# A change to a kernel

A Trainium2 kernel in raw Bass. Each change is traced through the code before it is run; then its result is given, and at the end why.

## The inputs

From the reference program:

~~~python
kernel_name = 'mk_prb_d1_jaxref_r4_b0a03f'
~~~

The reference program's inputs, by name, type and shape:

~~~text
L0_attn_x: float32 [1, 4096, 256]
L0_attn_Wq: float32 [256, 256]
L0_attn_Wk: float32 [256, 256]
L0_attn_Wv: float32 [256, 256]
L0_ffn_gate_w: float32 [8, 256]
L0_ffn_gate_b: float32 [8]
L0_ffn_w1: float32 [8, 256, 352]
L0_ffn_b1: float32 [8, 352]
L0_ffn_w3: float32 [8, 256, 352]
L0_ffn_b3: float32 [8, 352]
L0_ffn_w2: float32 [8, 352, 256]
L0_ffn_b2: float32 [8, 256]
L0_ffn_sw1: float32 [256, 352]
L0_ffn_sb1: float32 [352]
L0_ffn_sw3: float32 [256, 352]
L0_ffn_sb3: float32 [352]
L0_ffn_sw2: float32 [352, 256]
L0_ffn_sb2: float32 [256]
~~~

## The kernel

This version passes the check below. Parts that the changes do not touch are left out, as marked.

~~~python
import concourse.bass as bass
from concourse import mybir
from contextlib import ExitStack
T = 4096
D = 256
H = 16
HD = D // H
E = 8
NS = E + 1
F = 352
P = 128
EPS = 1e-5
NT = T // P
QC = 512
CH = 256
NCH = T // QC
TPC = QC // P
TPU = CH // P
DT = D // P
NJ = 2 * DT
NP_ = 2
SROW = 3 * HD
ROWS = SROW + NP_
SHIFT = 2 * HD
HALF = P // 2
ENERGY_SCALE = 1.0 / 16.0
BOUND_LIMIT = 40.0 * 16.0
SB = 3
NPB = 8
SETTLE = 10
QCH = 4
KB = 4
KTB = NT // KB
GS = 2 * NT
GH = 2 * GS
SWEEPS = 2 * H
VC = HD + 1
VW = 32
FT = [128, 128, 96]
VE = D + E
HEAD0_K = 8 * 16
HEAD_K = 4 * 16
HEAD_Q = 16 * 16
TOP = 2
ST = (TOP * T + E * (CH - 1)) // CH
SH = T // CH
UNITS = SH + ST
SA = 8
SZ = SA + ST
FIRST_VALUES = 12
FIRST_GROUPS = 2 * FIRST_VALUES + 3
UNIT_VALUES = 18
UNIT_GROUPS = 2 * UNIT_VALUES
TANH_AT = 39
JOINS = 5
SCATTERS = 3
LATE_LOADS = {0: 2, 1: 3, 3: 4, 6: 5, 11: 6, 16: 7}
BL = 32
NB_ = QC // BL
ROW_LOADS = 4
W13 = 2 * DT * F
W2C = 3 * D
GB = 3
GATHER_FROM = FIRST_GROUPS + SZ * UNIT_GROUPS + 24
GATHER_STEP = 3
X_LOADS = (0, 4, 8, 16, 24, NT)
WARM = 20
FIRST = NCH // 2
XRING = 4
PAIRS = NT // 2
SIDE_PAIR = 5
LATE_PAIR = 10
INNER = PAIRS - 2
LN_GROUPS = ((0, 4), (4, 8), (8, 12), (12, 16), (16, 24), (24, NT))
LN_LOAD = (0, 1, 2, 2, 3, 4)
def shared(u):
    return u < SA or SZ <= u < UNITS
def routed(u):
    return SA <= u < SZ
def width(u):
    return min(CH, BL * (SZ - u)) if routed(u) else CH
def part_of_tokens(u):
    return u if u < SA else u - ST
def unit_start(u):
    return FIRST_GROUPS + u * UNIT_GROUPS
def shared_loads(u):
    return sum(1 for v in range(u + 1) if shared(v) and v % 2 == u % 2)
def key_job(c):
    return 4 * c if c < FIRST else 4 * FIRST + DT * (c - FIRST)
def query_job(c):
    return 4 * c + DT if c < FIRST else 4 * FIRST + DT * c
def pair_bank(n):
    if n >= INNER:
        return 6
    if n < LATE_PAIR:
        return 0 if n < SIDE_PAIR else 4
    return 2 * ((n - LATE_PAIR) % 3)
def late_bank(m):
    return 2 + m % 3
def score_buffer(turn, g):
    return (turn * GH + g) % SB
def prob_slot(g):
    return g % NPB
def layer_program(nc, x, wqT, wkT, wvT, gT, gate_b, w1, w3, w2, b13, b2, ident, hones, prefix, ones, steps_c, out):
# ... lines 105 to 109 left out
    ALU = mybir.AluOpType
    ACT = mybir.ActivationFunctionType
    AX = mybir.AxisListType.X
    ds = bass.ds
    ctx = ExitStack()
    with ctx:
        def sb(name, shape, dt):
            return ctx.enter_context(nc.sbuf_tensor(name, shape, dt))
        def sem(name):
            return ctx.enter_context(nc.semaphore(name))
        qk_parts = nc.dram_tensor("qk_parts", (NP_, 2 * D, T), f32, kind="Internal").ap()
        qshift_parts = nc.dram_tensor("qshift_parts", (NP_, H, T), f32, kind="Internal").ap()
        xnT_rows = nc.dram_tensor("xnT_rows", (D, T), f32, kind="Internal").ap()
        slot_x = nc.dram_tensor("slot_x", (ST * CH, D), f32, kind="Internal").ap()
        slot_y = nc.dram_tensor("slot_y", (ST * CH, D), f32, kind="Internal").ap()
# ... lines 125 to 158 left out
        with ExitStack() as fallback:
            q_every = fallback.enter_context(nc.sbuf_tensor("q_every", [P, T], f32r))
            q_tile = fallback.enter_context(nc.sbuf_tensor("q_tile", [P, P], f32r))
        with ExitStack() as front:
            first_cols = front.enter_context(nc.sbuf_tensor("first_cols", [P, 3072], f32))
            wqk_lo = front.enter_context(nc.sbuf_tensor("wqk_lo", [P, 2, DT, D], f32r))
            wqk_hi = front.enter_context(nc.sbuf_tensor("wqk_hi", [P, 2, DT, D], f32r))
            wvg_lo = front.enter_context(nc.sbuf_tensor("wvg_lo", [P, DT, VE], f32r))
            wvg_hi = front.enter_context(nc.sbuf_tensor("wvg_hi", [P, DT, VE], f32r))
# ... lines 168 to 171 left out
        with ExitStack() as stage:
            x_parts = stage.enter_context(nc.sbuf_tensor("x_parts", [P, XRING * 2 * DT * QC], f32r))
            part_a = stage.enter_context(nc.sbuf_tensor("part_a", [P, 2 * NP_ * DT * QC], f32))
            x_full = stage.enter_context(nc.sbuf_tensor("x_full", [P, 2 * DT * QC], f32))
            part_q = stage.enter_context(nc.sbuf_tensor("part_q", [P, NP_ * DT * QC], f32))
# ... lines 177 to 195 left out
        sq = pflat[:, 2048:3072].bitcast(bf16).rearrange("p (w i n) -> p w i n", w=2, i=DT)
        wqk = part_q[:, 0:2 * DT * D].rearrange("p (w t n) -> p w t n", w=2, t=DT)
        wvg = part_q[:, 2 * DT * D:2 * DT * D + DT * VE].rearrange("p (t n) -> p t n", t=DT)
        qnorm = pflat[:, 6208:6208 + QC]
        spart = pflat[:, 6720:6720 + NP_ * QC].bitcast(f32r).rearrange("p (s n) -> p s n", s=NP_)
# ... lines 201 to 216 left out
        PS = ctx.enter_context(nc.psum_tensor("PS", [P, 8 * QC], f32))
        def bank(b, n=1):
            return PS[:, b * QC:(b + n) * QC]
# ... lines 220 to 233 left out
        s_sq = sem("s_sq")
        s_res = sem("s_res")
        s_kst = [sem("s_kst0"), sem("s_kst1")]
        s_qst = [sem("s_qst0"), sem("s_qst1")]
        s_qlate = [sem(f"s_qlate{i}") for i in range(NCH - FIRST)]
        s_wh = sem("s_wh")
        s_wl = sem("s_wl")
        s_vwh = sem("s_vwh")
        s_vwl = sem("s_vwl")
        s_xh = sem("s_xh")
        s_xl = sem("s_xl")
# ... lines 245 to 335 left out
        N_CONST = 4
        N_CONST2 = 6
        def stored(c):
            return (c // 2 + 1) * (16 * NP_)
        F_BANK = 6
        O_BANK = 7
        def f_half(w):
            return PS[:, F_BANK * QC + w * CH:F_BANK * QC + (w + 1) * CH]
        q_cols = qk_parts.rearrange("s p (w c i r n) -> s p w c i r n", w=2, c=QCH, i=2, r=2)
        shift_cols = qshift_parts.rearrange("s h (w c i r n) -> s h w c i r n", w=2, c=QCH, i=2, r=2)
        def load_q_rows(queue, h, sweep, landed):
            for r in range(2):
                for i in range(2):
                    dst = q_ring[r * HALF:r * HALF + ROWS, sweep, i * QC:(i + 1) * QC].bitcast(f32)
                    for s in range(2):
                        queue.dma_start(dst[s * HD:(s + 1) * HD], q_cols[s, ds(h * HD, HD), sweep, :, i, r, :]).then_inc(landed, 16)
                    queue.dma_start(dst[SHIFT + NP_:ROWS], q_cols[0, ds(h * HD, HD), sweep, :, i, r, :]).then_inc(landed, 16)
        def load_q_shift(queue, h, sweep, landed):
            for r in range(2):
                for i in range(2):
                    dst = q_ring[r * HALF + SHIFT:r * HALF + SHIFT + NP_, sweep, i * QC:(i + 1) * QC].bitcast(f32)
                    queue.dma_start(dst, shift_cols[:, ds(h, 1), sweep, :, i, r, :].rearrange("s h c n -> (s h) c n")).then_inc(landed, 16)
        def store_shift(queue, half):
            rows = slice(half * HALF, (half + 1) * HALF)
            cols = slice(half * T // 2, (half + 1) * T // 2)
            for s in range(NP_):
                queue.wait_ge(s_s1, NP_ * half + s + 1)
                queue.dma_start(qshift_parts[s, :, cols].rearrange("h (c t) -> c h t", c=FIRST), spart[rows, s, :].bitcast(f32)).then_inc(s_sst[half], 16)
        block = ctx.enter_context(nc.Block())
        @block.sync
        def _(sp):
            def load_x(i):
                lo, hi = X_LOADS[i], X_LOADS[i + 1]
                sp.dma_start(resid[:, lo:hi, :], x_v[:, lo:hi, :]).then_inc(s_x[i], 16)
            load_x(0)
            for w, src in enumerate((wqT, wkT)):
                sp.dma_start(wqk[:, w, :, :], src.rearrange("(t p) n -> p t n", p=P)).then_inc(s_const, 16)
            sp.dma_start(ident_sb[:, :], ident).then_inc(s_const, 16)
            load_x(1)
            sp.dma_start(hones_sb[:, :, :], hones).then_inc(s_const, 16)
            load_x(2)
            sp.dma_start(wvg[:, :, 0:D], wvT.rearrange("(t p) n -> p t n", p=P)).then_inc(s_const2, 16)
            sp.dma_start(wvg[:, :, D:VE], gT.rearrange("(t p) n -> p t n", p=P)).then_inc(s_const2, 16)
            load_x(3)
            load_x(4)
# ... lines 381 to 384 left out
            def load_k_chunk(n):
                for r in range(2):
                    dst = k_stack[r * HALF:r * HALF + ROWS, n * QC:(n + 1) * QC].bitcast(f32)
                    sp.dma_start(dst[0:SHIFT],
                                 qk_parts[0, D:D + HD, n * QC:(n + 1) * QC].unsqueeze(0).to_broadcast([2, HD, QC])).then_inc(s_k[n // 2], 16)
                    sp.dma_start(dst[SHIFT + NP_:ROWS], qk_parts[1, D:D + HD, n * QC:(n + 1) * QC]).then_inc(s_k[n // 2], 16)
            def load_k_rows(h, i):
                cols = slice(i * KTB * P, (i + 1) * KTB * P)
                for r in range(2):
                    dst = k_stack[r * HALF:r * HALF + ROWS, cols].bitcast(f32)
                    sp.dma_start(dst[0:SHIFT],
                                 qk_parts[0, ds(D + h * HD, HD), cols].unsqueeze(0).to_broadcast([2, HD, KTB * P])).then_inc(s_k[i], 16)
                    sp.dma_start(dst[SHIFT + NP_:ROWS], qk_parts[1, ds(D + h * HD, HD), cols]).then_inc(s_k[i], 16)
            x_rows = xnT_rows.rearrange("(t p) n -> p t n", p=P)
            def store_keys(c):
                for s, ready in enumerate((s_hi, s_res)):
                    sp.wait_ge(ready, key_job(c) + DT)
                    sp.dma_start(store_v[s][:, DT:2 * DT, c * QC:(c + 1) * QC], key_part[c % 2][:, s, :, :].bitcast(f32)).then_inc(s_kst[c % 2], 16)
            def store_queries(c):
                for s, ready in enumerate((s_hi, s_res)):
                    sp.wait_ge(ready, query_job(c) + DT)
                    landed = s_qst[c % 2] if c < FIRST else s_qlate[c - FIRST]
                    sp.dma_start(store_v[s][:, 0:DT, c * QC:(c + 1) * QC], query_part[c][:, s, :, :].bitcast(f32)).then_inc(landed, 16)
# ... lines 408 to 454 left out
            def expert_of(u):
                if shared(u):
                    return 0
                if u == SA:
                    sp.wait_ge(s_pos, 2)
                return sp.value_load(tile_slot[0:1, u - SA:u - SA + 1], min_val=1, max_val=E)
            def load_up(u):
                sp.wait_ge(s_w13, u)
                if u >= 2:
                    sp.wait_ge(s_prod, 3 * (u - 1))
                slot = expert_of(u)
                sp.dma_start(w13_raw[:, 0, :, :], w1[ds(slot, 1), :, :].rearrange("e (t p) n -> p (e t) n", p=P)).then_inc(s_w13r, 16)
                sp.dma_start(w13_raw[:, 1, :, :], w3[ds(slot, 1), :, :].rearrange("e (t p) n -> p (e t) n", p=P)).then_inc(s_w13r, 16)
                sp.dma_start(bias_sb[:, u % 2, :], b13[ds(slot, 1), :, :].rearrange("e p n -> (e p) n")).then_inc(s_b[u % 2], 16)
            def load_down(u):
                if u == 0:
                    sp.wait_ge(s_wz, 1)
                else:
                    sp.wait_ge(s_w2, u)
                slot = expert_of(u)
                sp.dma_start(w2_raw[:, 0:2, :], w2[ds(slot, 1), 0:2 * P, :].rearrange("e (t p) n -> p (e t) n", p=P)).then_inc(s_w2r, 16)
                sp.dma_start(w2_raw[0:FT[2], 2, :], w2[ds(slot, 1), 2 * P:F, :].rearrange("e p n -> (e p) n")).then_inc(s_w2r, 16)
                sp.dma_start(w2_raw[FT[2]:FT[2] + 1, 2, :], b2[ds(slot, 1), :]).then_inc(s_w2r, 16)
# ... lines 478 to 486 left out
            def next_queries(h, sweep):
                sp.wait_ge(s_scores, h * GH + (sweep + 1) * GS + sweep * SETTLE)
                load_q_rows(sp, h + 1, sweep, s_q[sweep])
                load_q_shift(sp, h + 1, sweep, s_q[sweep])
            def next_keys(h, i):
                sp.wait_ge(s_scores, h * GH + GS + 2 * KTB * (i + 1) + (SETTLE if i == KB - 1 else 0))
                load_k_rows(h + 1, i)
            def zero_rows(lo, hi):
                for i in range(lo, hi):
                    sp.wait_ge(s_scores, 10 + i)
                    sp.dma_start(slot_x[i * CH:(i + 1) * CH, :].rearrange("(p a) d -> p (a d)", p=P), zeros[:, :]).then_inc(s_zst, 16)
# ... lines 498 to 541 left out
        def _(pe):
# ... lines 543 to 549 left out
            def turn_first():
                for t in range(TPC):
                    pe.wait_ge(s_first, t + 1)
                    for dt in range(DT):
                        last = pe.transpose(bank(dt)[:, t * P:(t + 1) * P], xn[:, 0, t, dt * P:(dt + 1) * P], ident_sb[:, :])
                last.then_inc(s_tr, 1)
                turned[0] += 1
# ... lines 557 to 568 left out
            def first_project(w, i):
                for dt in range(DT):
                    pe.wait_ge(s_xt, dt + 1)
                    cols = xfull[:, 0, dt, :]
                    if w == 0:
                        cols = cols.rearrange("p (t j r) -> p j t r", t=TPC, j=QCH)
                    last = pe.matmul(bank(4 - 2 * w + i), wqk[:, w, dt, i * P:(i + 1) * P], cols, start=(dt == 0), stop=(dt == DT - 1))
                last.then_inc(s_qk, 1)
            def project(c, w, i, b):
                cols = slice(i * P, (i + 1) * P)
                def moving(buf, dt):
                    return buf[:, dt, :] if w else buf[:, dt, :].rearrange("p (t j r) -> p j t r", t=TPC, j=QCH)
                hi, lo = xh[c % XRING], xl[c % XRING]
                for dt in range(DT):
                    pe.wait_ge(s_xh, DT * c + dt + 1)
                    pe.matmul(bank(b), wqk_hi[:, w, dt, cols], moving(hi, dt), start=(dt == 0), stop=False)
                    pe.matmul(bank(b), wqk_lo[:, w, dt, cols], moving(hi, dt), start=False, stop=False)
                pe.wait_ge(s_xl, c + 1)
                for dt in range(DT):
                    last = pe.matmul(bank(b), wqk_hi[:, w, dt, cols], moving(lo, dt), start=False, stop=(dt == DT - 1))
                last.then_inc(s_qk, 1)
            def keys(c, i):
                if c == 1 and i == 0:
                    pe.wait_ge(s_wl, 1)
                pe.wait_ge(s_res, key_job(c - 1) + i + 1)
                project(c, 1, i, 2 + i)
            def queries(c, i):
                pe.wait_ge(s_res, query_job(c - 1) + i + 1)
                project(c, 0, i, 4 + i)
            def late_queries(c, i):
                m = (c - FIRST) * DT + i
                pe.wait_ge(s_res, key_job(NCH - 1) + m + 1 if m < DT else query_job(FIRST) + m - 2)
                if m == 2:
                    pe.wait_ge(s_vc, LATE_PAIR)
                project(c, 0, i, late_bank(m))
            def key_norms(c):
                pe.wait_ge(s_sq, key_job(c) + DT)
                own = slice(P - H - H * c, 2 * P - H - H * c)
                for dt in range(DT):
                    last = pe.matmul(bank(7), hones_b[:, dt, own], sq[:, 1, dt, :],
                                     start=(c == 0 and dt == 0), stop=(c == NCH - 1 and dt == DT - 1))
                last.then_inc(s_nk, 1)
            def query_norms(c):
                pe.wait_ge(s_sq, query_job(c) + DT)
                own = slice(P - H - H * c, 2 * P - H - H * c)
                for dt in range(DT):
                    last = pe.matmul(bank(6 if c < FIRST else 5), hones_b[:, dt, own], sq[:, 0, dt, :],
                                     start=(c % FIRST == 0 and dt == 0), stop=(c % FIRST == FIRST - 1 and dt == DT - 1))
                last.then_inc(s_nq, 1)
            def value_rows(n):
                if n == 0:
                    pe.wait_ge(s_vwl, 1)
                if n < SIDE_PAIR or n == LATE_PAIR:
                    pe.wait_ge(s_xt, DT * turned[0])
# ... lines 623 to 635 left out
                for i in range(2):
                    c, t = (2 * n + i) // TPC, (2 * n + i) % TPC
                    rows = slice(t * P, (t + 1) * P)
                    for dt in range(DT):
                        dst = bank(pair_bank(n) + i)[:, 0:VE]
                        pe.matmul(dst, xh[c % XRING][:, dt, rows], wvg_hi[:, dt, :], start=(dt == 0), stop=False)
                        pe.matmul(dst, xh[c % XRING][:, dt, rows], wvg_lo[:, dt, :], start=False, stop=False)
                        last = pe.matmul(dst, xl[c % XRING][:, dt, rows], wvg_hi[:, dt, :], start=False, stop=(dt == DT - 1))
                last.then_inc(s_v, 1)
                paired[0] = n + 1
# ... lines 646 to 751 left out
            def up(u, j, w):
                n = 0
                for dt in range(DT):
                    for a, b in ((w13_hi, x_hi), (w13_hi, x_lo), (w13_lo, x_hi)):
                        last = pe.matmul(f_half(w)[0:FT[j], 0:width(u)], a[u % 2][:, w, dt, j * P:j * P + FT[j]],
                                         b[:, dt * CH:dt * CH + width(u)], start=(n == 0), stop=(n == 3 * DT - 1))
                        n += 1
                return last
# ... lines 760 to 795 left out
            def next_scores(count):
                for n in range(issued[0], issued[0] + count):
                    if n < SB:
                        pe.wait_ge(s_vc, INNER)
                    if n >= SB:
                        pe.wait_ge(s_exp, n - SB + 1)
                        issued[2] = max(issued[2], n - SB + 1)
                    if n < H * GH:
                        scores(n // GH, n // GH, n % GH)
                issued[0] += count
            def next_values(count):
                for m in range(issued[1], issued[1] + count):
                    if issued[2] < 2 * m + 2:
                        pe.wait_ge(s_exp, 2 * m + 2)
                        issued[2] = 2 * m + 2
                    values(m // GS, m // NT % 2, m % NT)
                issued[1] += count
            def count_choices():
                pe.wait_ge(s_prod, 2)
                pe.wait_ge(s_mask, 1)
                cm = chosen[:, :, :].rearrange("p t e -> p (t e)")
                pe.matmul(bank(F_BANK)[:, 0:NT * E], prefix_sb[:, :], cm, start=True, stop=True)
                pe.matmul(bank(F_BANK)[:, NT * E:2 * NT * E], ones_sb[:, :], cm, start=True, stop=True).then_inc(s_pre, 1)
            def unit(u):
                next_scores(2)
                up_both(u, 0)
                next_scores(2)
                next_values(2)
                next_scores(3)
                up_both(u, 1)
                next_scores(2)
                next_values(2)
                next_scores(3)
                next_values(2)
                next_scores(3)
                next_values(2)
                next_scores(3)
                if u == 0:
                    count_choices()
                down_tile(u - 1, 0)
                down_tile(u - 1, 1)
                next_scores(3)
                next_values(2)
                next_scores(3)
                next_values(2)
                next_scores(3)
                up_both(u, 2)
                next_scores(2)
                next_values(2)
                next_scores(3)
                next_values(2)
                next_scores(3)
                next_values(2)
                next_scores(1)
            next_scores(SB)
            value_rows(INNER)
            next_scores(2)
            value_rows(INNER + 1)
            next_scores(2)
            pe.wait_ge(s_vin, 2)
            next_values(1)
            for n in range(2):
                next_scores(1)
                next_values(1)
            while issued[1] < FIRST_VALUES:
                next_scores(2)
                next_values(1)
            for u in range(UNITS):
                unit(u)
            for n in range(6):
                next_scores(2)
                next_values(1)
            down_tile(UNITS - 1, 0)
            down_tile(UNITS - 1, 1)
            while issued[1] < SWEEPS * NT:
                next_scores(2)
                next_values(1)
        @block.scalar
        def _(act):
            def root(g):
                lo, hi = LN_GROUPS[g]
                act.wait_ge(s_var, g + 1)
                nc.scalar.activation(ln_t[:, 1, lo:hi], ln_t[:, 0, lo:hi], ACT.Sqrt).then_inc(s_std, 1)
            def take_tokens(c):
                act.wait_ge(s_tr, c + 1)
                if c >= 2:
                    act.wait_ge(s_xd[c % 2], 16 * (c // 2))
                    act.wait_ge(s_xl, c - 1)
                for dt in range(DT):
                    nc.scalar.activation(xh[c % XRING][:, dt, :], bank(dt), ACT.Copy).then_inc(s_xh, 1)
                    nc.scalar.activation(xfull[:, c % 2, dt, :], bank(dt), ACT.Copy).then_inc(s_xt, 1)
            def take_first():
                act.wait_ge(s_tr, 1)
                for dt in range(DT):
                    nc.scalar.activation(xfull[:, 0, dt, :], bank(dt), ACT.Copy).then_inc(s_xt, 1)
                for dt in range(DT):
                    nc.scalar.activation(xh[0][:, dt, :], bank(dt), ACT.Copy).then_inc(s_xh, 1)
            def split_keys(c, i):
                if i == 0 and c >= 2:
                    act.wait_ge(s_kst[c % 2], stored(c - 2))
                if i == 0 and c:
                    act.wait_ge(s_nk, c)
                b = 2 + i
                act.wait_ge(s_qk, key_job(c) + i + 1)
                nc.scalar.activation(key_part[c % 2][:, 0, i, :], bank(b), ACT.Copy).then_inc(s_hi, 1)
                nc.scalar.activation(sq[:, 1, i, :], bank(b), ACT.Square).then_inc(s_sq, 1)
            def split_queries(c, i):
                if i == 0 and 2 <= c < 6:
                    act.wait_ge(s_qst[c % 2], stored(c - 2))
                if i == 0 and c == 6:
                    act.wait_ge(s_kst[1], stored(7))
                if i == 0 and c == 7:
                    act.wait_ge(s_kst[0], stored(6))
                if i == 0 and c:
                    act.wait_ge(s_nq, c)
                b = 4 + i if c < FIRST else late_bank((c - FIRST) * DT + i)
                act.wait_ge(s_qk, query_job(c) + i + 1)
                nc.scalar.activation(query_part[c][:, 0, i, :], bank(b), ACT.Copy).then_inc(s_hi, 1)
                nc.scalar.activation(sq[:, 0, i, :], bank(b), ACT.Square).then_inc(s_sq, 1)
            def keep_values(n):
                if n == 12:
                    act.wait_ge(s_qlate[0], 16 * NP_)
                act.wait_ge(s_v, n + 1)
                src = bank(pair_bank(n), 2).rearrange("p (i n) -> p i n", i=2)
                nc.scalar.activation(v_all[:, 2 * n:2 * n + 2, :], src[:, :, 0:VE], ACT.Copy).then_inc(s_vc, 1)
            root(0)
            take_first()
            root(1)
            act.wait_ge(s_const, 16 * N_CONST)
            nc.scalar.activation(wqk_hi[:, :, :, :], wqk, ACT.Copy).then_inc(s_wh, 1)
            split_keys(0, 0)
            split_keys(0, 1)
            take_tokens(1)
            split_queries(0, 0)
            split_queries(0, 1)
            root(2)
            act.wait_ge(s_const2, 16 * N_CONST2)
            nc.scalar.activation(wvg_hi[:, :, :], wvg, ACT.Copy).then_inc(s_vwh, 1)
            for c in range(1, FIRST):
                split_keys(c, 0)
                if c == 3:
                    root(4)
                split_keys(c, 1)
                if c > 1:
                    keep_values(2 * c - 3)
                split_queries(c, 0)
                take_tokens(c + 1)
                split_queries(c, 1)
                if c == 1:
                    root(3)
                keep_values(2 * c - 2)
            for c in range(FIRST, NCH):
                split_keys(c, 0)
                if c < NCH - 1:
                    take_tokens(c + 1)
                if c == FIRST:
                    keep_values(5)
                split_keys(c, 1)
                if c == FIRST:
                    root(5)
                    act.wait_ge(s_nq, FIRST)
                    nc.scalar.activation(qnorm[0:HALF, :], bank(6)[0:HALF, :], ACT.Sqrt).then_inc(s_qn, 1)
                keep_values(c + 2)
            split_queries(4, 0)
            split_queries(4, 1)
            split_queries(5, 0)
            split_queries(5, 1)
            act.wait_ge(s_kb, 1)
            nc.scalar.activation(kmax[:, 1:2], bank(7)[:, P:P + 1], ACT.Sqrt).then_inc(s_kroot, 1)
            split_queries(6, 0)
            split_queries(6, 1)
            split_queries(7, 0)
            split_queries(7, 1)
            keep_values(10)
            act.wait_ge(s_nq, NCH)
            nc.scalar.activation(qnorm[HALF:P, :], bank(5)[HALF:P, :], ACT.Sqrt).then_inc(s_qn, 1)
            nc.scalar.activation(rec[0:1, 0:1], ident_sb[0:1, 0:1], ACT.Exp)
            for n in range(11, INNER):
                keep_values(n)
            def tanh(u):
                act.wait_ge(s_prod, 3 * u + 3)
                if u:
                    act.wait_ge(s_hlo, u)
                nc.scalar.activation(hid[:, :, 0:width(u)], prod[u % 2][:, :, 0:width(u)], ACT.Tanh).then_inc(s_tanh, 1)
            for h in range(H):
                for g in range(GH):
                    if h == 0 and g == 5:
                        act.wait_ge(s_v, PAIRS)
                    if h == 0 and g == 6:
                        for half in range(2):
                            act.wait_ge(s_sst[half], 16 * NP_)
                    if h == 0 and g == 8:
                        act.wait_ge(s_lg_m, 1)
                        nc.scalar.activation(sc, bi, ACT.Exp).then_inc(s_lg_e, 1)
                    act.wait_ge(s_scores, h * GH + (g + 1))
                    nc.scalar.activation(probs[:, prob_slot(g), :], bank(2 * score_buffer(h, g), 2), ACT.Exp,
                                         scale=ENERGY_SCALE).then_inc(s_exp, 1)
                    u, place = divmod(h * GH + g - FIRST_GROUPS - TANH_AT, UNIT_GROUPS)
                    if place == 0 and 0 <= u < UNITS:
                        tanh(u)
            act.wait_ge(s_resid, SH + SWEEPS)
            for c in range(NCH - 2, NCH):
                nc.scalar.dma_start(out_v[:, c * TPC:(c + 1) * TPC, D - HD:D], resid[:, c * TPC:(c + 1) * TPC, D - HD:D]).then_inc(s_out, 16)
        @block.gpsimd
        def _(pool):
            nc.gpsimd.memset(hones_b[:, :, :], 0.0).then_inc(s_hb, 1)
            pool.wait_ge(s_xn, NCH - 1)
            nc.gpsimd.memset(v_head[:, :, :], 0.0).then_inc(s_ones, 1)
            pool.wait_ge(s_ones, 1)
            for r in range(2):
                nc.gpsimd.memset(k_stack[r * HALF + SHIFT:r * HALF + SHIFT + NP_, :].bitcast(f32), 1.0).then_inc(s_kone, 1)
                pool.wait_ge(s_kone, r + 1)
            nc.gpsimd.memset(v_head[:, :, HD:HD + 1], 1.0).then_inc(s_ones, 1)
            pool.wait_ge(s_ones, 2)
            for half in range(2):
                pool.wait_ge(s_qst[half], stored(FIRST - 2 + half))
            load_q_rows(nc.gpsimd, 0, 0, s_qfirst)
            store_shift(nc.gpsimd, 0)
            pool.wait_ge(s_sst[0], 16 * NP_)
            load_q_shift(nc.gpsimd, 0, 0, s_qfirst)
            pool.wait_ge(s_qlate[1], 16 * NP_)
            nc.gpsimd.memset(w2_raw[FT[2]:P, 2, :], 0.0).then_inc(s_wz, 1)
            pool.wait_ge(s_wz, 1)
            nc.gpsimd.memset(zeros[:, :], 0.0).then_inc(s_zero, 1)
            pool.wait_ge(s_zero, 1)
            def load_shared(u):
                if u >= 2:
                    pool.wait_ge(s_xboth, u - 1)
                nc.gpsimd.dma_start(slot_in[:, u % 2, :].rearrange("p (t n) -> p t n", t=DT),
                                    xnT_rows[:, part_of_tokens(u) * CH:(part_of_tokens(u) + 1) * CH].rearrange("(t p) n -> p t n", p=P)).then_inc(s_xin[u % 2], 16)
            def row_load(u):
                if u >= 2:
                    pool.wait_ge(s_scat[u % 2], 16 * TPU * TOP * (u // 2))
                rows = y_sb[:, u % 2, :].rearrange("p (t d) -> p t d", t=TPU)
                nc.gpsimd.dma_start(rows, x[0, u * CH:(u + 1) * CH, :].rearrange("(t p) d -> p t d", p=P)).then_inc(s_xs[u % 2], 16)
            def scatter(u):
                pool.wait_ge(s_scores, unit_start(1 + u // SCATTERS) + 4 + 10 * (u % SCATTERS))
                rows = y_sb[:, u % 2, :].rearrange("p (t d) -> p t d", t=TPU)
                pool.wait_ge(s_xs[u % 2], 16 * (u // 2 + 1))
                for t in range(TPU):
                    tile = u * TPU + t
                    last = nc.gpsimd.tensor_scalar(rows[:, t, :], rows[:, t, :], mv[:, tile, 0:1], rstd[:, tile:tile + 1],
                                                   ALU.subtract, ALU.mult)
                last.then_inc(s_xrow, 1)
                pool.wait_ge(s_xrow, u + 1)
                for t in range(TPU):
                    for k in range(TOP):
                        nc.gpsimd.indirect_dma_start(
                            out=slot_x, out_offset=bass.IndirectOffsetOnAxis(ap=pos[:, u * TPU + t, k:k + 1], axis=0),
                            in_=rows[:, t, :], in_offset=None).then_inc(s_scat[u % 2], 16)
                        if t == 0 and k == 0 and u + 1 < SH:
                            row_load(u + 1)
            def store_y(u):
                pool.wait_ge(s_yc, u + 1)
                nc.gpsimd.dma_start(slot_y[(u - SA) * CH:(u - SA + 1) * CH, :].rearrange("(t p) d -> p t d", p=P),
                                    y_sb[:, u % 2, :].rearrange("p (t d) -> p t d", t=TPU)).then_inc(s_yst[u % 2], 16)
            for half in range(2):
                pool.wait_ge(s_xd[half], 16 * FIRST)
            load_shared(0)
            load_shared(1)
            for u in range(SZ + 1):
                if u + 2 < SA or u + 2 in (SZ, SZ + 1):
                    load_shared(u + 2)
                if u == 0:
                    pool.wait_ge(s_pos, 1)
                    row_load(0)
                    pool.wait_ge(s_zst, 16 * ST)
                for v in range(SCATTERS * u, min(SCATTERS * (u + 1), SH)):
                    scatter(v)
                if routed(u - 1):
                    store_y(u - 1)
            pool.wait_ge(s_yst[0], 16 * ((ST + 1) // 2))
            pool.wait_ge(s_yst[1], 16 * (ST // 2))
            for c in range(NT):
                b = c % GB
                if c in LATE_LOADS:
                    load_shared(SZ + LATE_LOADS[c])
                if c >= GB:
                    pool.wait_ge(s_used, c - GB + 1)
                for k in range(TOP):
                    pool.wait_ge(s_scores, GATHER_FROM + GATHER_STEP * (TOP * c + k))
                    nc.gpsimd.indirect_dma_start(
                        out=got[b][:, k, :], out_offset=None, in_=slot_y,
                        in_offset=bass.IndirectOffsetOnAxis(ap=pos[:, c, k:k + 1], axis=0)).then_inc(s_got[b], 16)
        @block.vector
        def _(dve):
            steps = [0]
            def link(ins):
                steps[0] += 1
                ins.then_inc(s_dve, 1)
                dve.wait_ge(s_dve, steps[0])
            V = nc.vector
            V.memset(o_t[:, :, :], 0.0).then_inc(s_warm, 1)
            def variances(g):
                lo, hi = LN_GROUPS[g]
                dve.wait_ge(s_x[LN_LOAD[g]], 16)
                for t in range(lo, hi):
                    last = V.bn_stats(stats[:, t, :], resid[:, t, :])
                link(last)
                for t in range(lo, hi):
                    last = V.bn_aggr(mv[:, t, :], stats[:, t, :])
                link(last)
                V.tensor_scalar(ln_t[:, 0, lo:hi], mv[:, lo:hi, 1], EPS, None, ALU.add).then_inc(s_var, 1)
            def deviations(g):
                lo, hi = LN_GROUPS[g]
                dve.wait_ge(s_var, g + 1)
                dve.wait_ge(s_std, g + 1)
                link(V.reciprocal(rstd[:, lo:hi], ln_t[:, 1, lo:hi]))
                link(V.tensor_tensor(ln_t[:, 2, lo:hi], rstd[:, lo:hi], rstd[:, lo:hi], ALU.mult))
                link(V.tensor_tensor(ln_t[:, 2, lo:hi], ln_t[:, 2, lo:hi], ln_t[:, 0, lo:hi], ALU.mult))
                link(V.tensor_scalar(ln_t[:, 2, lo:hi], ln_t[:, 2, lo:hi], -0.5, 1.5, ALU.mult, ALU.add))
                link(V.tensor_tensor(rstd[:, lo:hi], rstd[:, lo:hi], ln_t[:, 2, lo:hi], ALU.mult))
            def normalise(c):
                if c >= 2:
                    dve.wait_ge(s_tr, c - 1)
                for t in range(TPC):
                    tile = c * TPC + t
                    last = V.tensor_scalar(xn[:, c % 2, t, :], resid[:, tile, :], mv[:, tile, 0:1], rstd[:, tile:tile + 1],
                                           ALU.subtract, ALU.mult)
                    if c == 0:
                        last.then_inc(s_first, 1)
                if c:
                    last.then_inc(s_xn, 1)
            def tokens_low(c):
                for dt in range(DT):
                    dve.wait_ge(s_xt, DT * c + dt + 1)
                    dve.wait_ge(s_xh, DT * c + dt + 1)
                    last = V.tensor_tensor(xl[c % XRING][:, dt, :], xfull[:, c % 2, dt, :], xh[c % XRING][:, dt, :].bitcast(f32), ALU.subtract)
                last.then_inc(s_xl, 1)
            def key_rest(c, i):
                dve.wait_ge(s_sq, key_job(c) + i + 1)
                buf = key_part[c % 2]
                V.tensor_tensor(buf[:, 1, i, :], bank(2 + i), buf[:, 0, i, :].bitcast(f32), ALU.subtract).then_inc(s_res, 1)
            def query_rest(c, i):
                dve.wait_ge(s_sq, query_job(c) + i + 1)
                buf = query_part[c]
                b = 4 + i if c < FIRST else late_bank((c - FIRST) * DT + i)
                V.tensor_tensor(buf[:, 1, i, :], bank(b), buf[:, 0, i, :].bitcast(f32), ALU.subtract).then_inc(s_res, 1)
            variances(0)
            deviations(0)
            normalise(0)
            dve.wait_ge(s_const, 16 * N_CONST)
            dve.wait_ge(s_hb, 1)
            V.tensor_copy(hones_b[:, :, P - H:P], hones_sb[:, :, :]).then_inc(s_hb, 1)
            variances(1)
            deviations(1)
            normalise(1)
            key_rest(0, 0)
            dve.wait_ge(s_wh, 1)
            V.tensor_tensor(wqk_lo[:, :, :, :], wqk, wqk_hi[:, :, :, :].bitcast(f32), ALU.subtract).then_inc(s_wl, 1)
            tokens_low(0)
            key_rest(0, 1)
            tokens_low(1)
            query_rest(0, 0)
            query_rest(0, 1)
            variances(2)
            deviations(2)
            normalise(2)
            dve.wait_ge(s_vwh, 1)
            V.tensor_tensor(wvg_lo[:, :, :], wvg, wvg_hi[:, :, :].bitcast(f32), ALU.subtract).then_inc(s_vwl, 1)
            for c in range(1, FIRST):
                key_rest(c, 0)
                if c == 3:
                    deviations(4)
                    normalise(4)
                key_rest(c, 1)
                if c == 1:
                    variances(3)
                query_rest(c, 0)
                tokens_low(c + 1)
                query_rest(c, 1)
                if c == 1:
                    deviations(3)
                    normalise(3)
                if c == 2:
                    variances(4)
                if c == 3:
                    normalise(5)
                    variances(5)
            for c in range(FIRST, NCH):
                key_rest(c, 0)
                if c < NCH - 1:
                    tokens_low(c + 1)
                key_rest(c, 1)
                if c == FIRST:
                    deviations(5)
                if c < NCH - 2:
                    normalise(c + 2)
            dve.wait_ge(s_nk, NCH)
            V.reduce_max(kmax[:, 0:1], bank(7), axis=AX).then_inc(s_mk, 1)
            query_rest(4, 0)
            dve.wait_ge(s_kt, 1)
            link(V.reduce_max(krow[0:1, P:P + H], bank(7)[0:1, 0:P].rearrange("p (c h) -> p h c", h=H), axis=AX))
            V.tensor_copy(krow[0:1, 0:P].rearrange("p (c h) -> p c h", h=H),
                          krow[0:1, P:P + H].unsqueeze(1).to_broadcast([1, NCH, H])).then_inc(s_krow, 1)
            query_rest(4, 1)
            query_rest(5, 0)
            query_rest(5, 1)
            dve.wait_ge(s_kroot, 1)
            link(V.tensor_scalar(kmax[:, 2:3], kmax[:, 1:2], -1.0, None, ALU.mult))
            def shift_rows(half):
                rows = slice(half * HALF, (half + 1) * HALF)
                dve.wait_ge(s_qn, half + 1)
                V.tensor_scalar(spart[rows, 0, :], qnorm[rows, :], kmax[rows, 2:3], None, ALU.mult).then_inc(s_s1, 1)
                dve.wait_ge(s_s1, NP_ * half + 1)
                V.scalar_tensor_tensor(spart[rows, 1, :], qnorm[rows, :], kmax[rows, 2:3], spart[rows, 0, :].bitcast(f32),
                                       ALU.mult, ALU.subtract).then_inc(s_s1, 1)
            shift_rows(0)
            query_rest(6, 0)
            query_rest(6, 1)
            query_rest(7, 0)
            query_rest(7, 1)
            dve.wait_ge(s_qn, 2)
            link(V.reduce_max(qbound[:, 0:1], qnorm, axis=AX))
            V.tensor_tensor(qbound[:, 1:2], qbound[:, 0:1], kmax[:, 1:2], ALU.mult).then_inc(s_gcol, 1)
            dve.wait_ge(s_grow, 1)
            link(V.reduce_max(flag_f[0:1, 0:1], bank(6)[0:1, 0:P], axis=AX))
            link(V.tensor_scalar(flag_f[0:1, 1:2], flag_f[0:1, 0:1], BOUND_LIMIT, None, ALU.is_le))
            link(V.tensor_scalar(flag_f[0:1, 2:3], flag_f[0:1, 1:2], -1.0, 1.0, ALU.mult, ALU.add))
            V.tensor_copy(flag_i[0:1, 0:1], flag_f[0:1, 2:3]).then_inc(s_flag, 1)
            shift_rows(1)
            dve.wait_ge(s_flag, 1)
            flag = dve.value_load(flag_i[0:1, 0:1], min_val=0, max_val=1)
            with dve.If(flag):
                dve.wait_ge(s_tr, NCH)
                dve.wait_ge(s_nk, NCH)
                dve.wait_ge(s_kst[1], stored(NCH - 1))
                for c in range(FIRST, NCH):
                    dve.wait_ge(s_qlate[c - FIRST], 16 * NP_)
                V.memset(q_every[SHIFT:SHIFT + NP_, :].bitcast(f32), 0.0).then_inc(s_qzero, 1)
                with dve.Fori(0, H) as h:
                    with dve.Fori(0, NT) as t:
                        dve.wait_ge(s_qzero, 1)
                        dve.wait_ge(s_gload, h * 64 + 64)
                        V.tensor_copy(q_tile[0:ROWS, :], q_every[0:ROWS, ds(t * P, P)].bitcast(f32)).then_inc(s_gq, 1)
                        for half in range(2):
                            dve.wait_ge(s_gs, h * (2 * NT) + t * 2 + (half + 1))
                            V.reduce_max(gmax[:, half:half + 1], bank(4 * half, 4), axis=AX).then_inc(s_gr, 1)
                        dve.wait_ge(s_gr, h * (2 * NT) + t * 2 + 2)
                        V.tensor_scalar(nmax[:, ds(t, 1), ds(h, 1)].rearrange("p a b -> p (a b)"), gmax[:, 0:1],
                                        gmax[:, 1:2], -1.0, ALU.max, ALU.mult).then_inc(s_loop, 1)
                        dve.wait_ge(s_loop, h * NT + t + 1)
                for half in range(2):
                    dve.wait_ge(s_sst[half], 16 * NP_)
                dve.wait_ge(s_gt, 1)
                for n in range(NCH):
                    if n:
                        dve.wait_ge(s_gst, 16 * n)
                    V.tensor_copy(spart[0:H, 0, :], PS[0:H, n * QC:(n + 1) * QC]).then_inc(s_gc, 1)
                    dve.wait_ge(s_gc, n + 1)
                    V.tensor_tensor(spart[0:H, 1, :], PS[0:H, n * QC:(n + 1) * QC], spart[0:H, 0, :].bitcast(f32), ALU.subtract).then_inc(s_shift, 1)
            def copy_v(h, i):
                tiles = slice(i * KTB, (i + 1) * KTB)
                V.tensor_copy(v_head[:, tiles, 0:HD], v_all[:, tiles, ds(h * HD, HD)]).then_inc(s_vh, 1)
            dve.wait_ge(s_ones, 2)
            def keep_inner(n):
                dve.wait_ge(s_v, n + 1)
                src = bank(pair_bank(n), 2).rearrange("p (i n) -> p i n", i=2)
                V.tensor_copy(v_all[:, 2 * n:2 * n + 2, :], src[:, :, 0:VE]).then_inc(s_vin, 1)
            for i in range(KB - 1):
                dve.wait_ge(s_vc, (i + 1) * (KTB // 2))
                copy_v(0, i)
            dve.wait_ge(s_qlate[0], 16 * NP_)
            keep_inner(INNER)
            keep_inner(INNER + 1)
            dve.wait_ge(s_vc, INNER)
            dve.wait_ge(s_vin, 2)
            copy_v(0, KB - 1)
            def bc(ap):
                return ap.unsqueeze(2).to_broadcast([P, NT, E])
            def over_tokens(ap):
                return ap.unsqueeze(1).to_broadcast([P, NT, E])
            lg = v_all[:, :, D:VE]
            down = over_tokens(steps_sb[:, 0:E])
            dve.wait_ge(s_kst[1], stored(NCH - 1))
            for c in (6, 7):
                dve.wait_ge(s_qlate[c - FIRST], 16 * NP_)
            for half in range(2):
                dve.wait_ge(s_xd[half], 16 * FIRST)
            link(V.reduce_max(rs[:, 0, :], lg, axis=AX))
            V.tensor_tensor(bi, lg, bc(rs[:, 0, :]), ALU.subtract).then_inc(s_lg_m, 1)
            dve.wait_ge(s_lg_e, 1)
            link(V.reduce_sum(rs[:, 0, :], sc, axis=AX))
            link(V.reciprocal(rs[:, 1, :], rs[:, 0, :]))
            link(V.tensor_tensor(sc, sc, bc(rs[:, 1, :]), ALU.mult))
            link(V.tensor_tensor(bi, sc, over_tokens(gb_sb[:, :]), ALU.add))
            for k, oh in enumerate((oh1, oh2)):
                link(V.reduce_max(rs[:, 0, :], bi, axis=AX))
                link(V.tensor_tensor(t1, bi, bc(rs[:, 0, :]), ALU.is_equal))
                link(V.tensor_tensor(t1, t1, down, ALU.mult))
                link(V.reduce_max(rs[:, 1, :], t1, axis=AX))
                link(V.tensor_tensor(oh, down, bc(rs[:, 1, :]), ALU.is_equal))
                if k == 0:
                    link(V.scalar_tensor_tensor(bi, oh, -3.0e38, bi, ALU.mult, ALU.add))
            V.tensor_tensor(chosen[:, :, :], oh1, oh2, ALU.add).then_inc(s_mask, 1)
            for k, oh in enumerate((oh1, oh2)):
                link(V.tensor_tensor(t1, sc, oh, ALU.mult))
                link(V.reduce_sum(weight[:, :, k], t1, axis=AX))
            def places():
                cnt, full, end, over, start, key, rank, rest, jump = (sizes[:, i, :] for i in range(9))
                for e in range(E):
                    last = V.tensor_tensor_scan(cum[:, :, e], ones_sb[:, 0:NT], ranks[:, 1, :, e], 0.0, ALU.mult, ALU.add)
                link(last)
                link(V.tensor_copy(cnt, cum[:, NT - 1, :]))
                def tiles_above(lo, dst):
                    link(V.tensor_scalar(over, cnt, -float(lo), None, ALU.add))
                    link(V.tensor_tensor(cmp_sz[:, :, :], over.unsqueeze(2).to_broadcast([P, E, E]),
                                         steps_sb[:, E:2 * E].unsqueeze(1).to_broadcast([P, E, E]), ALU.is_gt))
                    link(V.reduce_sum(dst, cmp_sz[:, :, :], axis=AX))
                tiles_above(CH - 0.5, full)
                tiles_above(E * CH + CH - 0.5, end)
                link(V.tensor_tensor(full, full, end, ALU.add))
                link(V.tensor_tensor_scan(end, ones_sb[:, 0:E], full, 0.0, ALU.mult, ALU.add))
                link(V.tensor_tensor(start, end, full, ALU.subtract))
                link(V.tensor_scalar(rest, full, float(CH), None, ALU.mult))
                link(V.tensor_tensor(key, cnt, rest, ALU.subtract))
                link(V.scalar_tensor_tensor(key, key, 2.0 * E, steps_sb[:, 0:E], ALU.mult, ALU.add))
                link(V.tensor_tensor(cmp_sz[:, :, :], key.unsqueeze(1).to_broadcast([P, E, E]),
                                     key.unsqueeze(2).to_broadcast([P, E, E]), ALU.is_gt))
                link(V.reduce_sum(rank, cmp_sz[:, :, :], axis=AX))
                link(V.tensor_scalar(rank, rank, end[:, E - 1:E], None, ALU.add))
                link(V.tensor_tensor(jump, rank, end, ALU.subtract))
                link(V.tensor_scalar(jump, jump, float(CH), None, ALU.mult))
                link(V.tensor_scalar(start, start, float(CH), None, ALU.mult))
                link(V.tensor_tensor(at, cum, ranks[:, 1, :, :], ALU.subtract))
                link(V.tensor_tensor(at, at, ranks[:, 0, :, :], ALU.add))
                link(V.tensor_tensor(t1, at, over_tokens(rest), ALU.is_ge))
# ... lines 1323 to 1340 left out
            def resid_written(ins):
                changed[0] += 1
                ins.then_inc(s_resid, 1)
            def take_output(n):
                dve.wait_ge(s_pv, n + 1)
                V.transpose(o_t[:, :, :].rearrange("p b d -> p (b d)"), bank(O_BANK)).then_inc(s_osb, 1)
# ... lines 1347 to 1358 left out
            def next_v(h, i):
                if i < KB - 1:
                    dve.wait_ge(s_pvb, h * (KB - 1) + (i + 1))
                else:
                    dve.wait_ge(s_pv, h * 2 + 2)
                copy_v(h + 1, i)
            def gate(u, j):
                if j == 0:
                    dve.wait_ge(s_b[u % 2], (u // 2) * 16 + 16)
                dve.wait_ge(s_ab, 3 * u + j + 1)
                V.tensor_scalar(gate_in[0:FT[j], 0:width(u)], f_half(0)[0:FT[j], 0:width(u)], bias_sb[0:FT[j], u % 2, j:j + 1], 0.5,
                                ALU.add, ALU.mult).then_inc(s_gin, 1)
            def product(u, j):
                dve.wait_ge(s_gin, 3 * u + j + 1)
                V.scalar_tensor_tensor(prod[u % 2][0:FT[j], j, 0:width(u)], f_half(1)[0:FT[j], 0:width(u)], bias_sb[0:FT[j], u % 2, 3 + j:4 + j],
                                       gate_in[0:FT[j], 0:width(u)], ALU.add, ALU.mult).then_inc(s_prod, 1)
            def hidden(u):
                dve.wait_ge(s_tanh, u + 1)
                V.scalar_tensor_tensor(hid[:, :, 0:width(u)], hid[:, :, 0:width(u)], 1.0, prod[u % 2][:, :, 0:width(u)], ALU.add, ALU.mult).then_inc(s_hid, 1)
            def hidden_hi(u):
                dve.wait_ge(s_hid, u + 1)
                own = slice(0, width(u))
                V.tensor_copy(hid_hi[:, 0:2, own], hid[:, 0:2, own])
                V.tensor_copy(hid_hi[0:FT[2], 2, own], hid[0:FT[2], 2, own]).then_inc(s_hhi, 1)
            def hidden_lo(u):
                dve.wait_ge(s_hhi, u + 1)
                own = slice(0, width(u))
                V.tensor_tensor(hid_lo[:, 0:2, own], hid[:, 0:2, own], hid_hi[:, 0:2, own].bitcast(f32), ALU.subtract)
                V.tensor_tensor(hid_lo[0:FT[2], 2, own], hid[0:FT[2], 2, own], hid_hi[0:FT[2], 2, own].bitcast(f32),
                                ALU.subtract).then_inc(s_hlo, 1)
            def up_hi(u):
                dve.wait_ge(s_w13r, 32 * (u + 1))
                V.tensor_copy(w13_hi[u % 2][:, :, :, :], w13_raw[:, :, :, :]).then_inc(s_w13h, 1)
            def up_lo(u):
                dve.wait_ge(s_w13h, u + 1)
                V.tensor_tensor(w13_lo[u % 2][:, :, :, :], w13_raw[:, :, :, :], w13_hi[u % 2][:, :, :, :].bitcast(f32), ALU.subtract).then_inc(s_w13, 1)
            def down_hi(u):
                dve.wait_ge(s_w2r, 48 * (u + 1))
                V.tensor_copy(w2_hi[:, :, :], w2_raw[:, :, :]).then_inc(s_w2h, 1)
            def down_lo(u):
                dve.wait_ge(s_w2h, u + 1)
                V.tensor_tensor(w2_lo[:, :, :], w2_raw[:, :, :], w2_hi[:, :, :].bitcast(f32), ALU.subtract).then_inc(s_w2, 1)
            def turn_tokens(u):
                dve.wait_ge(s_slots[u % 2], 16 * ROW_LOADS * ((u - SA) // 2 + 1))
                V.transpose(x_t[:, :], slot_in[:, u % 2, :]).then_inc(s_tt, 1)
            def tokens_hi(u):
                if shared(u):
                    dve.wait_ge(s_xin[u % 2], 16 * shared_loads(u))
                else:
                    dve.wait_ge(s_tt, u - SA + 1)
                dve.wait_ge(s_ab, 3 * u)
                V.tensor_copy(x_hi[:, :], slot_in[:, u % 2, :] if shared(u) else x_t[:, :]).then_inc(s_xhi, 1)
            def tokens_lo(u):
                dve.wait_ge(s_xhi, u + 1)
                V.tensor_tensor(x_lo[:, :], slot_in[:, u % 2, :] if shared(u) else x_t[:, :], x_hi[:, :].bitcast(f32),
                                ALU.subtract).then_inc(s_xboth, 1)
            def keep(u):
                dve.wait_ge(s_y, u + 1)
# ... lines 1417 to 1449 left out
            def join(u, count):
                for n in range(count if u >= SZ + 2 else 0):
                    if joined[0] < NT:
                        combine()
# ... lines 1454 to 1516 left out
def kernel(**inputs):
# ... lines 1518 to 1522 left out
    def columns(shared, routed):
        b = np.concatenate([shared[None], routed], 0)
        full = np.zeros((NS, 3 * P), b.dtype)
        full[:, :F] = b
        return full.reshape(NS, 3, P).transpose(0, 2, 1)
    def slots(shared, routed):
        return np.concatenate([shared[None], routed], 0)
# ... lines 1530 to 1544 left out
    aps = [nc.dram_tensor("in_" + n, v.shape, mb.dt.from_np(v.dtype), kind="ExternalInput").ap() for n, v in arrays.items()]
    out = nc.dram_tensor("out_0", (1, T, D), mb.dt.float32, kind="ExternalOutput").ap()
# ... lines 1547 to 1550 left out
~~~

## The check

Each version is built for the chip and then run in the instruction-level simulator with its race detector on. The run must end, and the outputs must be finite and agree with the reference within bounds. A version can fail by a data race, a semaphore race, a deadlock, NaN or inf, wrong values, a read of memory that it has not written, or a refusal by the build. The simulator fills memory that was never written with NaN and refuses most reads of bytes that still belong to an earlier tile.

## Change 1, to the kernel above

~~~diff
--- before.py
+++ after.py
@@ -933,16 +933,14 @@
             nc.scalar.activation(wvg_hi[:, :, :], wvg, ACT.Copy).then_inc(s_vwh, 1)
             for c in range(1, FIRST):
                 split_keys(c, 0)
-                if c == 3:
-                    root(4)
                 split_keys(c, 1)
                 if c > 1:
                     keep_values(2 * c - 3)
                 split_queries(c, 0)
                 take_tokens(c + 1)
                 split_queries(c, 1)
-                if c == 1:
-                    root(3)
+                if c < FIRST:
+                    root(c + 2)
                 keep_values(2 * c - 2)
             for c in range(FIRST, NCH):
                 split_keys(c, 0)
@@ -952,7 +950,6 @@
                     keep_values(5)
                 split_keys(c, 1)
                 if c == FIRST:
-                    root(5)
                     act.wait_ge(s_nq, FIRST)
                     nc.scalar.activation(qnorm[0:HALF, :], bank(6)[0:HALF, :], ACT.Sqrt).then_inc(s_qn, 1)
                 keep_values(c + 2)
@@ -999,6 +996,10 @@
         @block.gpsimd
         def _(pool):
             nc.gpsimd.memset(hones_b[:, :, :], 0.0).then_inc(s_hb, 1)
+            pool.wait_ge(s_wh, 1)
+            nc.gpsimd.tensor_tensor(wqk_lo[:, :, :, :], wqk, wqk_hi[:, :, :, :].bitcast(f32), ALU.subtract).then_inc(s_wl, 1)
+            pool.wait_ge(s_vwh, 1)
+            nc.gpsimd.tensor_tensor(wvg_lo[:, :, :], wvg, wvg_hi[:, :, :].bitcast(f32), ALU.subtract).then_inc(s_vwl, 1)
             pool.wait_ge(s_xn, NCH - 1)
             nc.gpsimd.memset(v_head[:, :, :], 0.0).then_inc(s_ones, 1)
             pool.wait_ge(s_ones, 1)
@@ -1141,26 +1142,23 @@
             deviations(1)
             normalise(1)
             key_rest(0, 0)
-            dve.wait_ge(s_wh, 1)
-            V.tensor_tensor(wqk_lo[:, :, :, :], wqk, wqk_hi[:, :, :, :].bitcast(f32), ALU.subtract).then_inc(s_wl, 1)
             tokens_low(0)
             key_rest(0, 1)
             tokens_low(1)
             query_rest(0, 0)
+            variances(2)
             query_rest(0, 1)
-            variances(2)
             deviations(2)
             normalise(2)
-            dve.wait_ge(s_vwh, 1)
-            V.tensor_tensor(wvg_lo[:, :, :], wvg, wvg_hi[:, :, :].bitcast(f32), ALU.subtract).then_inc(s_vwl, 1)
             for c in range(1, FIRST):
                 key_rest(c, 0)
-                if c == 3:
-                    deviations(4)
-                    normalise(4)
                 key_rest(c, 1)
                 if c == 1:
                     variances(3)
+                if c == 2:
+                    variances(4)
+                if c == 3:
+                    normalise(5)
                 query_rest(c, 0)
                 tokens_low(c + 1)
                 query_rest(c, 1)
@@ -1168,17 +1166,16 @@
                     deviations(3)
                     normalise(3)
                 if c == 2:
-                    variances(4)
+                    deviations(4)
+                    normalise(4)
+                    variances(5)
                 if c == 3:
-                    normalise(5)
-                    variances(5)
+                    deviations(5)
             for c in range(FIRST, NCH):
                 key_rest(c, 0)
                 if c < NCH - 1:
                     tokens_low(c + 1)
                 key_rest(c, 1)
-                if c == FIRST:
-                    deviations(5)
                 if c < NCH - 2:
                     normalise(c + 2)
             dve.wait_ge(s_nk, NCH)
~~~

### Trace

**Step 1. The diff, hunk by hunk.**
- ACT loop over c = 1..3: `root(4)` leaves the middle of c = 3, and `root(c + 2)` now runs after `split_queries(c, 1)` (ln_t, s_var, s_std).
- ACT second loop: `root(5)` leaves c = FIRST = 4.
- Pool: after the `hones_b` memset come a wait on s_wh and the `wqk_lo` subtraction (inc s_wl), then a wait on s_vwh and the `wvg_lo` subtraction (inc s_vwl).
- DVE prologue: both subtractions and their waits leave, and `variances(2)` moves ahead of `query_rest(0, 1)`.
- DVE c = 1..3: `variances(4)`, `deviations(4)`, `normalise(4)` and `variances(5)` fall in c = 2, `normalise(5)` and `deviations(5)` in c = 3.
- DVE second loop: `deviations(5)` leaves c = 4.

**Step 2. Do the ACT and DVE layer-norm orders still meet?** `root(g)` waits `s_var >= g + 1`, and `deviations(g)` waits `s_std >= g + 1`.
- g = 2: `variances(2)` raises s_var to 3 after `query_rest(0,0)`. ACT reaches `root(2)` after `split_queries(0,1)`, which does not depend on `deviations(2)`.
- c = 1: `variances(3)` follows `key_rest(1,1)`. ACT issues `root(3)` after `split_queries(1,1)` and s_std becomes 4. DVE needs it only after `query_rest(1,1)`.
- c = 2: `variances(4)` gives s_var 5, `root(4)` gives s_std 5, then `deviations(4)`, `normalise(4)`, and `variances(5)` gives 6.
- c = 3: `root(5)` needs s_var 6, produced by DVE at the end of c = 2 after `root(4)`, which ACT has already passed. `deviations(5)` comes after `query_rest(3,1)`.

`if c < FIRST` is always true here, so roots 3, 4, 5 are each issued once and in order. There is no cycle.

**Step 3. Are the normalise inputs ready?** Group 4 is tiles 16..23, which are chunks 4 and 5. `normalise(4)` and `normalise(5)` both follow `deviations(4)`, whose last instruction is linked to a wait. Chunks 6 and 7 use group 5 (tiles 24..31), completed by `deviations(5)` at c = 3, ahead of `normalise(6)` at c = 4. The DMA waits `s_x[LN_LOAD[g]]` remain inside `variances`.

**Step 4. Is xn overwritten too early?** `normalise(4)` waits s_tr >= 3, `normalise(5)` s_tr >= 4. DVE has already passed `tokens_low(3)`, which needs `take_tokens(3)` and therefore s_tr >= 4. Both waits hold without new work from PE. The s_xn increments still run through chunks 1..7 in order, so Pool's `s_xn, NCH - 1` = 7 is reachable.

**Step 5. Can Pool run the new subtractions?** Operands are SBUF tensors: `wqk` and `wvg` are views of `part_q`, and the others are f32r SBUF tensors. None is in PSUM. The Trainium skill allows `tensor_tensor` on GPSIMD and forbids it PSUM. It does not say anything about f32r outputs from Pool. All operands span 128 partitions, and no Pool instruction here reads what the preceding one wrote, so the core-to-core hazard does not arise.

**Step 6. Are the weights loaded before Pool reads them?** ACT waits `s_const, 16 * N_CONST` before `wqk_hi` and `s_const2, 16 * N_CONST2` before `wvg_hi`. The increments of s_wh and s_vwh sit on those copies, so Pool inherits the load order. Readers of the lows are PE: `keys(1,0)` waits s_wl, and `value_rows(0)` waits s_vwl. Read-after-write closes.

**Step 7. Who overwrites the bytes Pool reads?** `part_q` has NP_*DT*QC = 2048 columns. `wqk` takes 0..1023. `wvg` starts at 2*DT*D = 1024 and takes DT*VE = 2*264 = 528, up to 1551. Exactly one [P, 2, 2, 512] part buffer fits in `part_q`: s = 0 is columns 0..1023, s = 1 is 1024..2047.

The lines that map the part buffers are left out. The printed code narrows it. A chunk-0 buffer is excluded: `key_rest(0,0)` and `query_rest(0,0)` in the passing DVE order precede the `wvg_lo` read, and would have destroyed columns 1024..1535. Reuse is by c % 2 (`s_qst[c % 2]`, `s_kst[c % 2]`), so a part buffer here is the odd one, first written in c = 1. By its name and size `part_q` is the odd query buffer. If it were instead the odd key buffer, the first write would come earlier still.

**Step 8. Is the wqk half protected?** ACT writes columns 0..511 in `split_queries(1,0)` after `s_qk >= query_job(1) + 1`. PE reaches that increment after `keys(1,0)`, which waited `s_wl, 1`. Pool's read of `wqk` is therefore complete. The same chain covers `split_keys(1,0)`. This half closes.

**Step 9. Is the wvg half protected?** DVE `query_rest(1,0)` writes `buf[:, 1, 0, :]`, columns 1024..1535, after `s_sq >= query_job(1) + 1`. Before the change DVE itself read `wvg` earlier in its FIFO. Now only an s_vwl path could order it, and the printed wait on s_vwl is in `value_rows(0)`.

Could `value_rows(0)` precede `queries(1,0)` on PE? ACT runs `split_queries(1,0)`, `take_tokens(2)`, `split_queries(1,1)`, `keep_values(0)`. Pair 0 and the transposes share banks 0 and 1. If `value_rows(0)` came before chunk 2's transposes, those would need pair 0 evacuated first, yet ACT wants `take_tokens(2)` before `keep_values(0)`. So chunk 2 is turned first, turned[0] is 3, and `value_rows(0)` waits s_xt >= 6. That comes from `take_tokens(2)`, after `split_queries(1,0)`, which needs `queries(1,0)`. Hence `queries(1,0)` always precedes `value_rows(0)`.

The chain into `query_rest(1,0)` thus carries s_wl but not s_vwl. ACT waits on neither, and s_vwh only precedes Pool's read. Pool's `wvg` read and DVE's write to the same columns are unordered. For the odd key buffer, `key_rest(1,0)` has the same gap.

**Step 10. Remaining places.** Later reuse of `wqk_lo` and `wvg_lo` goes through PE's reads, which follow s_wl and s_vwl. The delayed Pool memsets keep their s_ones and s_kone counts.

**Step 11. Weighing.** The layer-norm reordering holds. The moved `wvg_lo` subtraction lost DVE's own order (its `s_dve` waits in `variances(3)`) that kept `query_rest(1,0)` behind it, and no printed semaphore replaces it. A race detector should report this even if Pool usually finishes first. The residual doubt is the unprinted buffer mapping and any unprinted s_vwl wait. The forecast is a data race on `part_q`.

Verdict before the run: it fails with a data race (chance of passing: 12 in 100).

### Result

The version failed with a data race.

~~~text
RaceCondition: Single-core race (core 0)
WRITE(part_q) without proper synchronization with prior op READ(part_q) which is Pool instruction #8, but this WRITE is only synchronized with Pool instructions through #7.
Prior Instruction I-22591 :  PL TensorTensor wait:S[s_vwh]>=1 out=[dt.float32r@wvg_lo_set:[[528, 128], [1, 528]]] in=[dt.float32@part_q_set+1024:[[2048, 128], [1, 528]], dt.float32@wvg_hi_set:[[528, 128], [1, 528]]] op=AluOpType.subtract  update:S[s_vwl]++1
Current Instruction I-23458 : DVE TensorTensor wait:S[s_sq]>=7 out=[dt.float32r@part_q_set+1024:[[2048, 128], [1, 512]]] in=[dt.float32@PS_set+2048:[[4096, 128], [1, 512]], dt.float32@part_q_set:[[2048, 128], [1, 512]]] op=AluOpType.subtract  update:S[s_res]++1
~~~

## Trying a fix

Step 9 found this fault. The prior read is Pool's `wvg_lo` subtraction over `part_q` columns 1024..1551. The current write is DVE's `query_rest(1, 0)` over 1024..1535, waiting only `s_sq` >= 7. A wait on `s_vwl` before that write has to replace the lost DVE order.

~~~diff
--- before.py
+++ after.py
@@ -1129,4 +1129,6 @@
                 V.tensor_tensor(buf[:, 1, i, :], bank(2 + i), buf[:, 0, i, :].bitcast(f32), ALU.subtract).then_inc(s_res, 1)
             def query_rest(c, i):
+                if c == 1 and i == 0:
+                    dve.wait_ge(s_vwl, 1)
                 dve.wait_ge(s_sq, query_job(c) + i + 1)
                 buf = query_part[c]
~~~

The increment of `s_vwl` sits on Pool's reading instruction, so the wait orders that read before `query_rest(1, 0)` and, by queue order, `query_rest(1, 1)`. No cycle appears: Pool needs `s_vwh`, which ACT raises before its c loop after `root(2)`, and DVE has issued `variances(2)` by then. The count is a single increment. ACT's writes over `wqk` already follow `s_wl` through PE. The remaining doubt is a second race in unprinted lines. Chance of passing: 88 in 100.

The patched version passed the check.

The run confirms that one wait on `s_vwl` before `query_rest(1, 0)` orders it behind Pool's read. It cures the race and keeps both subtractions on Pool; the patched version was not run on a chip. DVE gives up overlap between that read and its work from `query_rest(1, 0)` on. A PE wait on `s_vwl` before `queries(1, 0)` would also order it, but was not tried. No run tested the layer-norm moves alone.

## Why change 1 failed

The rule is a write-after-read across engines: engines run in parallel and need a semaphore between them, as the Trainium skill's architecture page states. Before the change, DVE's own `s_dve` waits in `variances(3)`, with the `wvg_lo` subtraction issued ahead of the c loop and `query_rest(1, 0)` after them, protected these bytes. A chip has the same missing order and could compute wrong `wvg_lo`; how often is not run.

The trace in hindsight. Step 9 decided it: a chain carrying `s_wl` but not `s_vwl`. Step 7 inferred from left-out lines that `part_q` is the odd query buffer, and the message confirms it for chunk 1. Its reuse by `c % 2` does not hold for query chunks 6 and 7, which wait on `s_kst[1]` and `s_kst[0]`, but the finding does not need them. Step 9's placement of `value_rows(0)` after `queries(1, 0)` leans on left-out lines too, and the message agrees as far as it goes. Step 8's claim for `wqk` fits the patched version, which adds no wait there and passed. The unprinted `s_vwl` wait left as a doubt in step 11 is settled: none ordered this write. No second fault showed.

To carry over. When a read moves to another engine, check every later writer of the source's bytes, under all its view names, for an order behind the moved instruction's completion, by a direct wait or through a chain of semaphores as for `wqk`, since the old engine's own waits no longer cover the read.
